# A change to a kernel

A Trainium2 kernel in raw Bass. Each change is traced through the code before it is run; then its result is given, and at the end why.

## The inputs

From the reference program:

~~~python
kernel_name = 'mk_xattn_ffn_d4_seqx_r8_631e70'
~~~

The reference program's inputs, by name, type and shape:

~~~text
x: float32 [64, 64, 128]
ctx_1024: float32 [64, 64, 128]
mask_Bx1xSxS2_ff0: float32 [64, 1, 64, 64]
L0_xattn_wq: float32 [128, 128]
L0_xattn_bq: float32 [128]
L0_xattn_wk: float32 [128, 128]
L0_xattn_bk: float32 [128]
L0_xattn_wv: float32 [128, 128]
L0_xattn_bv: float32 [128]
L0_xattn_wo: float32 [128, 128]
L0_xattn_bo: float32 [128]
L0_xattn_time_decay: float32 []
L0_ffn_router_w: float32 [8, 128]
L0_ffn_w1: float32 [8, 128, 512]
L0_ffn_w2: float32 [8, 512, 128]
L1_ffn_gate_w: float32 [8, 128]
L1_ffn_gate_b: float32 [8]
L1_ffn_W1: float32 [8, 128, 512]
L1_ffn_b1: float32 [8, 512]
L1_ffn_W2: float32 [8, 512, 128]
L1_ffn_b2: float32 [8, 128]
L2_xattn_wq: float32 [128, 16, 8]
L2_xattn_wk: float32 [128, 16, 8]
L2_xattn_wv: float32 [128, 16, 8]
L2_xattn_wo: float32 [16, 8, 128]
L2_ffn_weight: float32 [128, 128]
L2_ffn_bias: float32 [128]
L3_xattn_W_qa: float32 [8, 128, 128]
L3_xattn_b_qa: float32 [8, 128]
L3_xattn_W_ka: float32 [8, 128, 128]
L3_xattn_b_ka: float32 [8, 128]
L3_xattn_W_va: float32 [8, 128, 128]
L3_xattn_b_va: float32 [8, 128]
L3_xattn_W_qt: float32 [8, 128, 128]
L3_xattn_b_qt: float32 [8, 128]
L3_xattn_W_kt: float32 [8, 128, 128]
L3_xattn_b_kt: float32 [8, 128]
L3_xattn_W_vt: float32 [8, 128, 128]
L3_xattn_b_vt: float32 [8, 128]
L3_xattn_W_o: float32 [8, 128, 128]
L3_xattn_b_o: float32 [8, 128]
L3_xattn_W_ffn: float32 [8, 128, 128]
L3_xattn_b_ffn: float32 [8, 128]
L3_xattn_gamma: float32 [8, 128]
L3_xattn_beta: float32 [8, 128]
L3_xattn_gating_factor: float32 [8]
L3_ffn_scale: float32 [128]
L3_ffn_centroids: float32 [8, 128]
L3_ffn_up_w: float32 [8, 128, 512]
L3_ffn_down_w: float32 [8, 256, 128]
~~~

## The kernel

This version passes the check below. Parts that the changes do not touch are left out, as marked.

~~~python
from contextlib import ExitStack
import concourse.bass as bass
from concourse import mybir
ALU = mybir.AluOpType
ACT = mybir.ActivationFunctionType
F32 = mybir.dt.float32
AX_X = mybir.AxisListType.X
NT = 32
# ... lines 9 to 14 stand in the diff
ROW = ["bv0", "bo0", "bv3", "bo3", "bffn3", "b2ffn", "scale3"]
SM = ["r0", "r1", "c3", "gb", "revi", "nh"]
CST = {"ident": 128, "ones": 128, "tri": 128, "cos": 128, "sin": 128, "dist": 64, "causal": 64, "km8": 4, "km16": 2, "jm": 4, "DS": 128, "DG": 1, "e0": 16, "e1": 16, "chunk": 40}
class Sig:
    def __init__(self, sem, by, counts):
        self.sem, self.by, self.up = sem, by, (sem, by)
# ... lines 21 to 26 left out
class Eng:
    def __init__(self, e, own):
        self.e, self.own, self.n, self.met, self.prev = e, own, 0, {}, None
    def wait_ge(self, sig, stage, i):
        if i >= 0 and self.met.get(sig.sem.name, 0) < sig.at(stage, i):
            self.met[sig.sem.name] = sig.at(stage, i)
            self.e.wait_ge(sig.sem, sig.at(stage, i))
    def after(self, n):
        if self.met.get(self.own.name, 0) < n:
            self.met[self.own.name] = n
            self.e.wait_ge(self.own, n)
    def tick(self, ins):
        ins.then_inc(self.own, 1)
        self.n += 1
        return self.n
# ... lines 42 to 51 left out
def build(nc, x, ctx_in, mask, wsq, cols, rows, smalls, consts, wq2, w1a, w2a, w1b, w2b, b1, b2, upw, dnw, out):
    with ExitStack() as es:
        def sb(name, shape, dt=F32):
            return es.enter_context(nc.sbuf_tensor(name, shape, dt))
        def psum(name, n):
            return es.enter_context(nc.psum_tensor(name, [128, n], F32))
        def sig(name, by=1, **counts):
            return Sig(es.enter_context(nc.semaphore(name)), by, counts)
        V, S, G, T = nc.vector, nc.scalar, nc.gpsimd, nc.tensor
        X = sb("X", [128, NT, 128])
# ... lines 62 to 66 left out
        K = {n: sb("k_" + n, [128, c]) for n, c in CST.items()}
# ... lines 68 to 83 left out
        uni = sb("uni", [128, 12288])
# ... lines 85 to 101 left out
        carry = sb("carry", [128, 16])
        small = sb("small", [128, 160])
        pads = sb("pads", [128, 48])
# ... lines 105 to 126 stand in the diff
        def col(n):
            i = COL.index(n)
            return C[:, i:i + 1]
# ... lines 130 to 146 left out
        ld_bias = sig("ld_bias", 16, F1=2)
        ld_w = [sig(f"ld_w{e}", 16, F0=2, F1=2, F3=2) for e in range(8)]
        zeroed = sig("zeroed", 16, su=5)
        scat = [sig(f"scat{h}", 16, F0=32, F1=32, F3=32) for h in range(2)]
        fetched = [sig(f"fetched{i}", 16, F0=6, F1=4, F3=3) for i in range(4)]
        stored = [sig(f"stored{i}", 16, F0=12, F1=8, F3=5) for i in range(2)]
        gathered = [sig(f"gathered{i}", 16, F0=8, F1=8, F3=4) for i in range(8)]
        sent = sig("sent", 16, F3=8)
        s_csq, s_exp, s_zero = sig("s_csq", su=1), sig("s_exp", su=1), sig("s_zero", su=1)
        s_tr, s_cc, s_ny, s_nyc = sig("s_tr", su=8), sig("s_cc", su=8), sig("s_ny", su=1), sig("s_nyc", su=1)
        s_wq, s_wt, s_wc = sig("s_wq", su=1), sig("s_wt", su=1), sig("s_wc", su=1)
        per = {L: NT for L in ("A0", "A1", "A2", "A3")}
        pro = {L: NT for L in ("A0", "A2", "A3")}
# ... lines 160 to 169 left out
            sig(n, A3=NT) for n in ("a_ve2", "a_rs2", "a_xn2", "a_N", "a_Nc", "a_Z", "a_zb", "a_xz"))
        m_ve, m_rs = (sig(n, F0=NBK, F1=NBK, F2=NBK, F3=NBK) for n in ("m_ve", "m_rs"))
        f_xn, f_xT, f_xc = sig("f_xn", F0=NBK, F1=NBK, F2=NBK, F3=NBK), sig("f_xT", F0=NBK, F1=NBK, F2=NBK, F3=NBK), sig("f_xc", F0=NBK, F1=NBK, F2=NBK, F3=NBK)
# ... lines 173 to 183 stand in the diff
        n_tab, n_ht, n_hcA, n_hcV = sig("n_tab", F3=1), sig("n_ht", F3=39), sig("n_hcA", F3=19), sig("n_hcV", F3=20)
        own = {n: es.enter_context(nc.semaphore(n + "_own")) for n in ("sp", "pool", "act", "dve", "pe")}
        KINDS = {"A0": 0, "A1": 1, "A2": 2, "A3": 3}
        NEXT = {"A0": "F0", "A1": "F1", "A2": "F2", "A3": "F3"}
        def sp_setup(q):
            q.e.dma_start(ident[:, :], consts["ident"]).then_inc(*ld_id.up)
# ... lines 190 to 192 left out
            for n in CST:
                if n != "ident":
# ... lines 195 to 199 left out
            for i in range(4):
                q.e.dma_start(X[:, 8 * i:8 * i + 8, :], xv[:, 8 * i:8 * i + 8, :]).then_inc(*ld_x[i].up)
# ... lines 202 to 208 stand in the diff
        def sp_weights(q, L, wa, wb, dst2):
            for e in range(8):
# ... lines 211 to 219 stand in the diff
            q.wait_ge(f_yo, L, i)
            q.e.dma_start(SP[L][1][128 * c:128 * (c + n), :].rearrange("(c p) d -> p c d", p=128),
                          o.rearrange("p (c d) -> p c d", c=n)).then_inc(*stored[i % 2].up)
        def sp_sparse(q, L):
            groups = chunks(L)
            for h in range(2):
                q.wait_ge(scat[h], L, NT - 1)
            for i in range(3):
                sp_fetch(q, L, i, *groups[i][1:])
            for i in range(len(groups)):
                if i + 3 < len(groups):
                    sp_fetch(q, L, i + 3, *groups[i + 3][1:])
                sp_store(q, L, i, *groups[i][1:])
        def sp_nearest(q, L):
            q.wait_ge(scat[0], L, NT - 1)
# ... lines 235 to 244 left out
            for t in range(3, NT, 4):
                q.wait_ge(f_cb, L, t)
                q.e.dma_start(ov[:, t - 3:t + 1, :], X[:, t - 3:t + 1, :]).then_inc(*sent.up)
            q.wait_ge(sent, L, 7)
        def sp_program(e):
# ... lines 250 to 254 left out
            sp_sparse(q, "F0")
            sp_weights(q, "F1", w1b, w2b, W2)
            q.e.dma_start(B1[:, :, :], b1).then_inc(*ld_bias.up)
            q.e.dma_start(b2r[:, :, :], b2.unsqueeze(0).to_broadcast([128, 8, 128])).then_inc(*ld_bias.up)
            sp_sparse(q, "F1")
            q.e.dma_start(big2[:, 0:2048].rearrange("p (t k) -> p t k", t=NT), mv_).then_inc(*ld_mask.up)
            q.wait_ge(m_rs, "F2", NBK - 1)
            sp_weights(q, "F3", upw, dnw, W2n)
            sp_nearest(q, "F3")
        def chunks(L):
            out_ = []
            for e in range(8):
                c = e * (11 if L == "F0" else 5)
                for n in (4, 4, 3) if L == "F0" else (3, 2):
                    out_.append((e, c, n))
                    c += n
            return out_
# ... lines 272 to 277 stand in the diff
            v = Vb[i]
            if kind == 3:
# ... lines 280 to 284 left out
        def tile(t):
            return 0 <= t < NT
        def pe_setup(p):
            banks = [b0[:, :], b1p[:, :], b2p[:, :]]
            p.wait_ge(ld_id, "su", 1)
            for g in range(8):
                p.wait_ge(ld_ctx[g // 2], "su", 0)
                p.wait_ge(s_cc, "su", g - 3)
                for j in range(4):
                    ins = T.transpose(banks[g % 3][:, 128 * j:128 * j + 128], cin[:, 4 * g + j, :], ident[:, :])
# ... lines 295 to 297 left out
            T.matmul(b7[:, 0:8], ones[:, :], csq[:, :], start=True, stop=True).then_inc(*s_ny.up)
            p.wait_ge(s_wq, "su", 0)
            p.wait_ge(s_nyc, "su", 0)
            T.transpose(b7[:, 0:128], qv[5][:, 0:128], ident[:, :]).then_inc(*s_wt.up)
        def pe_attention(p, L, after):
# ... lines 303 to 305 left out
            def TR(t):
# ... lines 307 to 310 left out
                T.transpose(b0[:, 0:128], xn[t % 6][:, :], ident[:, :]).then_inc(*a_T.up)
            def PJ(t):
                ct = CT[:, 128 * t:128 * t + 128]
                if kind in (0, 2):
# ... lines 315 to 317 left out
                    T.matmul(b1p[:, 128:256], w_(f"L{kind}q"), xnT[t % 4][:, :], start=True, stop=True).then_inc(*a_QK.up)
# ... lines 319 to 382 left out
            def OTr(t):
# ... lines 384 to 390 left out
                T.transpose(b0[:, 0:128], O[t % 2], ident[:, :]).then_inc(*a_OT.up)
            def Y(t):
# ... lines 393 to 399 left out
                T.matmul(b2p[:, 0:128], OT[t % 2], w_(("L0o", "", "L2o", "o3")[kind]), start=True, stop=True).then_inc(*a_Y.up)
            def T2(t):
# ... lines 402 to 404 left out
                T.transpose(b0[:, 0:128], ty[t % 2], ident[:, :]).then_inc(*a_N.up)
            def Z(t):
# ... lines 407 to 410 left out
                T.matmul(b2p[:, 0:128], nT[t % 2], w_("ffn3"), start=True, stop=True).then_inc(*a_Z.up)
# ... lines 412 to 417 left out
            for s in range(NT + 5):
# ... lines 419 to 436 left out
                if two and tile(s - 4):
                    Z(s - 4)
# ... lines 439 to 457 stand in the diff
                p.wait_ge(f_xc, L, B)
                for j in range(4):
                    c = 8 * (4 * (B % 4) + j)
                    ins = T.matmul(LG[B // 4][:, c:c + 8], xT2[B % 2][:, 128 * j:128 * j + 128], sm(("r0", "r1")[kind]),
                                   start=True, stop=True)
                ins.then_inc(*f_lg.up)
            def logits(B):
                tb = (b0, b2p)[B % 2]
# ... lines 466 to 472 stand in the diff
                if B % 4 == 3:
                    products(B)
            def ranks(H):
                n = 16 * nc_
                p.wait_ge(f_oh, L, H)
                T.matmul(bP[:, 512 * H + 256:512 * H + 256 + n], ones[:, :], picks, start=True, stop=True)
                T.matmul(bP[:, 512 * H:512 * H + n], tri[:, :], picks, start=True, stop=True).then_inc(*f_rk.up)
            def up(i):
                e, c, n = groups[i]
# ... lines 482 to 485 left out
                for j in range(4):
# ... lines 487 to 492 left out
                    T.matmul(HB[j][:, 0:nt], W1[:, e, 128 * j:128 * j + 128], xT3, start=True, stop=True).then_inc(*f_up.up)
            def down(i):
                e, c, n = groups[i]
                h = uni[:, 2048 * (i % 2):2048 * (i % 2) + 2048].rearrange("p (c n) -> p c n", c=4)
                p.wait_ge(f_yo, L, i - 2)
# ... lines 498 to 514 left out
            p.wait_ge(f_gt, L, 1)
# ... lines 516 to 540 left out
        def pe_nearest(p, L):
            xr = uni[:, 0:4096].rearrange("p (t d) -> p t d", t=NT)
            xT2 = [uni[:, 6144 + 512 * i:6656 + 512 * i] for i in range(2)]
            tmp3 = uni[:, 7296 + 256 * 3:][:, 0:256]
            p.wait_ge(a_xz, "A3", NT - 1)
            for B in range(NBK + 1):
                if B < NBK:
                    tb = (b0, b2p)[B % 2]
# ... lines 549 to 561 left out
            T.matmul(b7[:, 0:256], ones[:, :], tmp3, start=True, stop=True).then_inc(*f_rk.up)
            T.matmul(b2p[:, 0:256], tri[:, :], tmp3, start=True, stop=True).then_inc(*f_rk.up)
# ... lines 564 to 569 left out
            def up(c):
# ... lines 571 to 573 left out
                T.matmul(HN[c % 3], xT3[c // 4 % 2][:, 128 * (c % 4):128 * (c % 4) + 128],
                         big1[:, bass.ds(expert[c] * 512, 512)], start=True, stop=True).then_inc(*f_up.up)
# ... lines 576 to 581 left out
            def down(c):
                g = c // 4
                p.wait_ge(n_hcV, L, c // 2) if c % 2 == 0 else p.wait_ge(n_hcA, L, c // 2)
                p.wait_ge(f_yo, L, g - 2)
# ... lines 586 to 603 left out
        def pe_program(e):
# ... lines 605 to 608 left out
            pe_attention(p, "A1", lambda: p.wait_ge(f_yo, "F0", 23))
            pe_sparse(p, "F1")
            pe_attention(p, "A2", lambda: p.wait_ge(f_yo, "F1", 15))
# ... lines 612 to 614 left out
        def act_setup(a):
            a.wait_ge(ld_const, "su", 17)
            S.activation(ratio[:, 0:1], col("gf"), ACT.Exp, scale=-1.0).then_inc(*s_exp.up)
# ... lines 618 to 621 left out
        def act_attention(a, L, after):
# ... lines 623 to 625 left out
            def TR(t):
# ... lines 627 to 638 left out
                S.activation(xnT[t % 4][:, :], b0[:, 0:128], ACT.Copy).then_inc(*a_Tc.up)
            def PJ(t):
                a.wait_ge(a_SC, L, t - 2)
                if kind in (0, 2):
                    a.wait_ge(a_QK, L, t)
                    a.wait_ge(a_Kx, L, t)
                    for j in range(4):
                        o = Qx[:, 512 * (t % 2) + 128 * j:512 * (t % 2) + 128 * j + 128]
                        ins = S.activation(o, b1p[:, 128:256], ACT.Identity,
                                           scale=(K["jm"] if kind == 0 else jm2)[:, j:j + 1],
# ... lines 649 to 674 left out
            def EX(t):
# ... lines 676 to 679 left out
                S.activation(sS[t % 2], sS[t % 2], ACT.Exp, scale=(1.0, 8 ** -0.5, 1.0, 0.25)[kind]).then_inc(*a_ex.up)
# ... lines 681 to 685 left out
            def OTr(t):
                if kind != 1:
                    a.wait_ge(a_OT, L, t)
                    a.wait_ge(a_Y, L, t - 2)
                    S.activation(OT[t % 2], b0[:, 0:128], ACT.Copy).then_inc(*a_Oc.up)
            def T2(t):
                a.wait_ge(a_N, L, t)
                a.wait_ge(a_Z, L, t - 2)
                S.activation(nT[t % 2], b0[:, 0:128], ACT.Identity, scale=col("gamma"), bias=col("beta")).then_inc(*a_Nc.up)
# ... lines 695 to 718 left out
        def act_turn(a, L, i, n):
            base = 6144 if L == "F3" else 8192
            a.wait_ge(f_et, L, i)
            if L == "F3":
                a.wait_ge(f_up, L, 4 * i - 5)
            else:
                a.wait_ge(f_up, L, 4 * (i - 2) + 3)
# ... lines 726 to 733 stand in the diff
                a.wait_ge(f_lg, L, B - 2)
                S.activation(xT2[B % 2], (b0, b2p)[B % 2][:, :], ACT.Copy).then_inc(*f_xc.up)
            def exps(H):
                a.wait_ge(f_ls, L, H)
                S.activation(r2, r0, ACT.Exp).then_inc(*f_le.up)
            def up(i):
                e, c, n = groups[i]
# ... lines 741 to 757 left out
            a.wait_ge(f_gt, L, 1)
# ... lines 759 to 766 left out
        def act_qlin(a, L):
            for B in range(NBK):
                a.wait_ge(f_xT, L, B)
                a.wait_ge(q_Y, L, B - 2)
                S.activation(uni[:, 9216 + 512 * (B % 2):9728 + 512 * (B % 2)], b0[:, :], ACT.Copy).then_inc(*f_xc.up)
        def act_nearest(a, L):
# ... lines 773 to 782 left out
            for i in range(NBK + 5):
# ... lines 784 to 797 left out
                if 0 <= B < NBK:
                    a.wait_ge(f_xT, L, B)
                    a.wait_ge(f_lg, L, B - 2)
                    S.activation(uni[:, 6144 + 512 * (B % 2):6656 + 512 * (B % 2)], (b0, b2p)[B % 2][:, :], ACT.Copy).then_inc(*f_xc.up)
# ... lines 802 to 818 left out
        def act_program(e):
# ... lines 820 to 823 left out
            act_attention(a, "A1", lambda: a.wait_ge(f_yo, "F0", 23))
            act_sparse(a, "F1")
            act_attention(a, "A2", lambda: a.wait_ge(f_yo, "F1", 15))
# ... lines 827 to 867 left out
        def dve_setup(d):
# ... lines 869 to 880 left out
            d.after(d.n)
            dve_round(15, wdT[:, :], qv[5][:, 0:128], 128, am[0], qv[0:5]).then_inc(*s_wq.up)
            V.memset(zero[:, :], 0.0).then_inc(*s_zero.up)
# ... lines 884 to 887 left out
        def dve_moments(d, F, B, done, L):
            mb = mvb[B]
            for j in range(4):
                d.wait_ge(done, L, 4 * B + j)
                n = d.tick(V.bn_stats(stb[j][:, :], X[:, 4 * B + j, :]))
            d.after(n)
            for j in range(4):
# ... lines 895 to 918 stand in the diff
            def LNa(t):
                d.after(stat[t])
                stat[t] = d.tick(V.bn_aggr(mv[t % 4][:, :], stt_[t % 4][:, :]))
            def LNv(t):
                d.after(stat[t])
                V.tensor_scalar(ve[t % 4][:, :], mv[t % 4][:, 1:2], 1e-5, None, ALU.add).then_inc(*a_ve.up)
            def LNb(t):
# ... lines 926 to 929 left out
                V.tensor_scalar(xn[t % 6][:, :], X[:, t, :], mv[t % 4][:, 0:1], rs[t % 4][:, :],
                                ALU.subtract, ALU.mult).then_inc(*a_xn.up)
            def PJ(t):
                km = K["km8"][:, :].unsqueeze(2).to_broadcast([128, 4, 128])
# ... lines 934 to 977 left out
            def SC(t):
# ... lines 979 to 992 left out
                elif kind == 1:
                    d.wait_ge(a_Pb, L, t - 2)
                    V.tensor_tensor(s3, p3, K["causal"][:, :].unsqueeze(1).to_broadcast([128, 16, 64]), ALU.mult).then_inc(*a_Se.up)
# ... lines 996 to 998 left out
                else:
# ... lines 1000 to 1002 left out
                    V.tensor_tensor(s3, p3, m_.unsqueeze(2).to_broadcast([128, nh, 1024 // nh]), ALU.subtract).then_inc(*a_Se.up)
# ... lines 1004 to 1040 left out
            def Y(t):
# ... lines 1042 to 1044 left out
                if kind == 3:
# ... lines 1046 to 1050 left out
                    n = d.tick(V.bn_stats(stt_[q][:, :], ty[t % 2]))
                    d.after(n)
                    n = d.tick(V.bn_aggr(mv[q][:, :], stt_[q][:, :]))
                    d.after(n)
# ... lines 1055 to 1058 left out
                V.tensor_tensor(X[:, t, :], X[:, t, :], b2p[:, 0:128], ALU.add).then_inc(*a_xr.up)
            def N2(t):
                q = 4 + t % 2
                d.wait_ge(a_rs2, L, t)
                V.tensor_scalar(ty[t % 2], ty[t % 2], mv[q][:, 0:1], rs[q][:, :], ALU.subtract, ALU.mult).then_inc(*a_xn2.up)
            def Z(t):
                d.wait_ge(a_Z, L, t)
# ... lines 1066 to 1074 stand in the diff
            LNb(0)
            LNb(1)
            PJ(0)
# ... lines 1078 to 1080 left out
            for s in range(NT + 5):
                if kind == 1 and tile(s - 1):
                    MX(s - 1)
                if tile(s - 4):
                    Y(s - 4)
                if tile(s + 1):
# ... lines 1087 to 1096 stand in the diff
                    LNa(s + 3)
                    LNv(s + 3)
                if tile(s):
# ... lines 1100 to 1110 left out
        def dve_sparse(d, L):
            kind = int(L == "F1")
            rows_ = 1408 if kind == 0 else 640
# ... lines 1114 to 1136 stand in the diff
                    return r[i][:, 0:16 * n].rearrange("p (t e) -> p t e", t=16)
                def s1(i):
                    return r[i][:, 0:16].unsqueeze(2)
                def bc(i):
                    return s1(i).to_broadcast([128, 16, 8])
                go = d.step
                revi = sm("revi").unsqueeze(1).to_broadcast([128, 16, 8])
                d.wait_ge(f_lg, L, 4 * H + 3)
                if kind == 1:
                    go(V.tensor_tensor, v3(0), lg, sm("gb").unsqueeze(1).to_broadcast([128, 16, 8]), ALU.add)
                else:
                    go(V.tensor_copy, v3(0), lg)
                go(V.tensor_reduce, s1(1), v3(0), AX_X, ALU.max)
                d.after(d.n)
                V.tensor_tensor(v3(0), v3(0), bc(1), ALU.subtract).then_inc(*f_ls.up)
                d.wait_ge(f_le, L, H)
                go(V.tensor_reduce, s1(3), v3(2), AX_X, ALU.add)
                go(V.reciprocal, s1(13), s1(3))
                go(V.tensor_tensor, v3(4), v3(2), bc(13), ALU.mult)
                oh = v3(8, 16)
                for c in range(2):
                    go(V.tensor_reduce, s1(5 + c), v3(4), AX_X, ALU.max)
# ... lines 1159 to 1164 stand in the diff
                        break
                    go(V.tensor_tensor, oh[:, :, 8 * c:8 * c + 8], v3(7), bc(9), ALU.is_equal)
                    if c == 0:
                        go(V.scalar_tensor_tensor, v3(4), oh[:, :, 0:8], -2.0, v3(4), ALU.mult, ALU.add)
                if kind == 0:
                    d.after(d.n)
                    V.tensor_tensor(v3(10), oh[:, :, 0:8], oh[:, :, 8:16], ALU.add).then_inc(*f_oh.up)
                n = 16 * nc_
                pad = 8 * nc_
                d.wait_ge(f_rk, L, H)
                go(V.tensor_copy, pre[0][:, pad:pad + n], bP[:, 512 * H + 256:512 * H + 256 + n])
                for k, st in enumerate((1, 2, 4, 8)):
                    u, v = pre[k % 2], pre[(k + 1) % 2]
                    go(V.tensor_tensor, v[:, pad:pad + n], u[:, pad:pad + n], u[:, pad - nc_ * st:pad + n - nc_ * st], ALU.add)
                go(V.tensor_tensor, pre[1][:, pad:pad + n], bP[:, 512 * H:512 * H + n], pre[0][:, pad - nc_:pad + n - nc_], ALU.add)
                rk = pre[1][:, pad:pad + n].rearrange("p (t e) -> p t e", t=16)
                go(V.tensor_tensor, rk, rk, carry[:, 0:nc_].unsqueeze(1).to_broadcast([128, 16, nc_]), ALU.add)
                if H == 0:
                    go(V.tensor_copy, carry[:, 0:nc_], pre[0][:, pad + n - nc_:pad + n])
                if kind == 0:
                    go(V.tensor_tensor, s1(13), s1(5), s1(6), ALU.add)
# ... lines 1186 to 1191 stand in the diff
                go(V.tensor_tensor, w16, oh, base[:, :].unsqueeze(1).to_broadcast([128, 16, 16]), ALU.mult)
                go(V.tensor_reduce, pc(32).unsqueeze(2), r[11][:, 0:256].rearrange("p (c e) -> p c e", e=8), AX_X, ALU.add)
                ds, dg = pc(64), r[13][:, 32:33]
                go(V.tensor_scalar, ds, K["DS"][:, 32 * H:32 * H + 32], K["DG"][:, 0:1], float(8 * rows_), ALU.add, ALU.add)
                go(V.tensor_scalar, dg, K["DG"][:, 0:1], float(8 * rows_), None, ALU.add)
# ... lines 1197 to 1201 left out
                go(V.tensor_reduce, pc(0).unsqueeze(2), r[11][:, 0:256].rearrange("p (c e) -> p c e", e=8), AX_X, ALU.add)
                kp = pc(96)
                go(V.tensor_scalar, kp, pc(0), cap, None, ALU.is_lt)
                go(V.tensor_tensor, pc(128), pc(0), pc(32), ALU.add)
                go(V.tensor_tensor, pc(160), pc(128), ds, ALU.subtract)
                go(V.tensor_tensor, pc(160), pc(160), kp, ALU.mult)
# ... lines 1208 to 1218 stand in the diff
                h = uni[:, 2048 * (i % 2):2048 * (i % 2) + 2048].rearrange("p (c n) -> p c n", c=4)
                d.wait_ge(f_dn, L, i - 2)
                d.wait_ge(ld_bias, L, 1)
# ... lines 1222 to 1239 stand in the diff
            for B in range(4):
                logits(B)
            route(0)
            for B in range(4, NBK):
                logits(B)
            d.wait_ge(f_gt, L, 0)
            route(1)
            for h in range(2):
                d.wait_ge(scat[h], L, NT - 1)
# ... lines 1249 to 1254 stand in the diff
        def dve_qlin(d, L):
            xn2 = [uni[:, 512 * i:512 * i + 512] for i in range(4)]
            xq = [uni[:, 2048 + 512 * i:2560 + 512 * i] for i in range(4)]
            bufs = [[uni[:, 4096 + 512 * (5 * i + j):4608 + 512 * (5 * i + j)] for j in range(5)] for i in range(2)]
            def norm(B):
                mb = mvb[B]
                d.wait_ge(m_rs, L, B)
                d.wait_ge(q_out, L, B - 4)
                for j in range(4):
                    ins = V.tensor_scalar(xn2[B % 4][:, 128 * j:128 * j + 128], X[:, 4 * B + j, :], mb[:, 2 * j:2 * j + 1],
                                          mb[:, 12 + j:13 + j], ALU.subtract, ALU.mult)
# ... lines 1266 to 1287 left out
            def second(B):
                xb = X[:, 4 * B:4 * B + 4, :].rearrange("p t d -> p (t d)")
                d.wait_ge(q_Y, L, B)
                d.wait_ge(q_xb, L, B)
                V.tensor_tensor(xb, xb, b1p[:, :], ALU.add).then_inc(*q_xr.up)
# ... lines 1293 to 1304 left out
        def dve_nearest(d, L):
# ... lines 1306 to 1308 left out
            pre = [uni[:, 9344 + 384 * i:9728 + 384 * i] for i in range(2)]
# ... lines 1310 to 1315 left out
            for i in range(NBK + 4):
# ... lines 1317 to 1319 left out
                if 0 <= B < NBK:
                    mb = mvb[B]
                    d.wait_ge(m_rs, L, B)
                    d.wait_ge(n_sq, L, B - 4)
                    d.wait_ge(f_xa, L, B - 4)
# ... lines 1325 to 1357 left out
            V.tensor_tensor(v3(tmp[3]), v3(tmp[2]), along(mn), ALU.is_equal).then_inc(*f_oh.up)
# ... lines 1359 to 1391 left out
            for i in range(NC + 4):
# ... lines 1393 to 1402 left out
                if 0 <= c < NC and c % 4 == size(c // 4) - 1:
# ... lines 1404 to 1408 left out
                    V.tensor_copy(uni[:, 9472 + 512 * (g % 2):][:, 0:n], YB[g % 2][:, 0:n]).then_inc(*f_yo.up)
            for t in range(NT):
                d.wait_ge(gathered[t % 8], L, t // 8)
                d.wait_ge(f_xa, L, t // 4)
                V.tensor_tensor(X[:, t, :], X[:, t, :], gb[t % 8][:, :], ALU.add).then_inc(*f_cb.up)
        def dve_program(e):
# ... lines 1415 to 1419 left out
            dve_sparse(d, "F0")
            dve_attention(d, "A1", "F0")
            dve_sparse(d, "F1")
            dve_attention(d, "A2", "F1")
            dve_qlin(d, "F2")
            dve_attention(d, "A3")
            dve_nearest(d, "F3")
        def pool_moments(g, F, B):
            mb = mvb[B]
# ... lines 1429 to 1440 stand in the diff
            after()
            for i in range(4):
                vb = vview(kind, i)
                if two:
                    g.alone()
                    g.raises(G.memset(Vb[i][:, 0:272], 1.0), a_vi, L, i)
                else:
                    g.alone()
                    g.step(G.memset, Vb[i], 0.0)
                    g.step(G.memset, vb[0:64, :, :, 0, 8:9], 1.0)
                    g.after(g.n)
                    g.raises(G.memset(vb[64:128, :, :, 1, 8:9], 1.0), a_vi, L, i)
# ... lines 1453 to 1458 stand in the diff
                g.wait_ge(a_ve, L, t)
                g.alone()
                g.raises(G.tensor_tensor(rs[t % 4][:, :], ve[t % 4][:, :], sm("nh")[:, 0:1], ALU.pow), a_rs, L, t)
            def XB(t):
                if kind == 0:
                    g.wait_ge(a_xn, L, t)
                    g.alone()
                    g.raises(G.tensor_tensor(X[:, t, :], X[:, t, :], row("bo0"), ALU.add), a_xb, L, t)
            def PJ(t):
# ... lines 1468 to 1472 left out
                g.raises(G.tensor_tensor(kt_, a4[:, :, 0, :], a4[:, :, 1, :], ALU.add), a_ks, L, t)
# ... lines 1474 to 1489 left out
            def SB(t):
# ... lines 1491 to 1493 left out
                g.raises(G.tensor_tensor(s3, s3, mx[t % 2][:, 0:16].unsqueeze(2).to_broadcast([128, 16, 64]), ALU.subtract), a_sb, L, t)
            def Y(t):
                if kind == 1:
                    g.wait_ge(a_On, L, t)
                    g.alone()
                    g.raises(G.tensor_tensor(X[:, t, :], X[:, t, :], O[t % 2], ALU.add), a_xr, L, t)
                elif two:
# ... lines 1501 to 1503 left out
                    g.raises(G.tensor_tensor(ty[2 + t % 2], xn[t % 6][:, :], row("bo3"), ALU.add), a_yb, L, t)
                    q = 4 + t % 2
                    g.wait_ge(a_ve2, L, t)
                    g.alone()
# ... lines 1508 to 1514 stand in the diff
                PJ(0)
                PR(0)
# ... lines 1517 to 1523 stand in the diff
                    Y(s - 4)
                if two and tile(s + 1):
# ... lines 1526 to 1532 left out
                if two and tile(s + 1):
                    PR(s + 1)
# ... lines 1535 to 1543 stand in the diff
                g.wait_ge(f_is, L, h)
                for t in range(16 * h, 16 * h + 16):
                    for c in range(2):
                        pool_scatter(g, L, t, c, h)
        def pool_qlin(g, L):
# ... lines 1549 to 1553 left out
            def second(B):
                xb = X[:, 4 * B:4 * B + 4, :]
                g.wait_ge(f_xn, L, B)
                g.alone()
                g.raises(G.tensor_tensor(xb, xb, row("b2ffn").unsqueeze(1).to_broadcast([128, 4, 128]), ALU.add), q_xb, L, B)
# ... lines 1559 to 1574 left out
        def pool_nearest(g, L):
            xnb = [uni[:, 4096 + 512 * i:4608 + 512 * i].rearrange("p (t d) -> p t d", t=4) for i in range(4)]
            r1, rr = small[:, 32:64], small[:, 64:96]
            for i in range(NBK + 2):
# ... lines 1579 to 1581 left out
                if 0 <= B < NBK:
                    xb = X[:, 4 * B:4 * B + 4, :]
# ... lines 1584 to 1597 left out
            for t in range(NT):
                g.wait_ge(f_cb, L, t - 8)
                G.indirect_dma_start(gb[t % 8][:, :], None, SP[L][1],
                                     bass.IndirectOffsetOnAxis(ap=idxS[:, t, 0:1], axis=0)).then_inc(*gathered[t % 8].up)
        def pool_program(e):
# ... lines 1603 to 1606 left out
            pool_attention(g, "A1", lambda: g.wait_ge(f_yo, "F0", 23), "F0")
            pool_sparse(g, "F1")
            pool_attention(g, "A2", lambda: g.wait_ge(f_yo, "F1", 15), "F1")
# ... lines 1610 to 1614 left out
        def _(e):
            sp_program(e)
        @block.gpsimd
        def _(e):
            pool_program(e)
        @block.scalar
        def _(e):
            act_program(e)
        @block.vector
        def _(e):
            dve_program(e)
        @block.tensor
        def _(e):
            pe_program(e)
def kernel(**inp):
# ... lines 1630 to 1650 left out
    wide = np.broadcast_to
# ... lines 1652 to 1695 left out
~~~

## The check

Each version is built for the chip and then run in the instruction-level simulator with its race detector on. The run must end, and the outputs must be finite and agree with the reference within bounds. A version can fail by a data race, a semaphore race, a deadlock, NaN or inf, wrong values, a read of memory that it has not written, or a refusal by the build. The simulator fills memory that was never written with NaN and refuses most reads of bytes that still belong to an earlier tile. The race detector takes semaphore waits and drains, with what follows from them, as order. Queue order serves between TensorE's matmuls and transposes, except in the row-tile case below; on another engine it does not order a compute instruction's write after an earlier compute instruction's read, whatever the distance. It also counts as data races, when nothing orders them, two engines on one PSUM bank and 32-partition quadrant, reads included; two matmuls from different row tiles of one tiling mode into one bank and quadrant; and two Pool instructions in which different Q7 cores both read or both write the same 16 partitions, the cores being counted from each operand's start partition. A wait on an engine's compute instruction covers its earlier compute instructions. Most reads of SBUF or PSUM bytes last written under another tensor's name are refused, padding included.

## Change 1, to the kernel above

~~~diff
--- before.py
+++ after.py
@@ -9,6 +9,7 @@
 NBK = 8
 NEG = -1000000000.0
 MAGIC = 12582912.0
+RW = 132
 SQ = ["L0q", "L0k", "L0v", "L0o", "L2q", "L2k", "L2v", "L2o", "qa", "qar", "ka", "kar", "qt", "qtr", "kt", "ktr",
       "va", "vt", "o3", "ffn3"]
 COL = ["bq0", "bk0", "qa", "qar", "ka", "kar", "qt", "qtr", "kt", "ktr", "gamma", "beta", "gf", "td"]
@@ -105,22 +106,23 @@
         etab = sb("etab", [128, 40], mybir.dt.int32)
         SP = {}
         for L, n in (("F0", 11), ("F1", 5)):
-            SP[L] = (nc.dram_tensor(f"{L}_xbuf", (8 * n * 128 + 8192, 128), F32).ap(),
+            SP[L] = (nc.dram_tensor(f"{L}_xbuf", (8 * n * 128 + 8192, RW), F32).ap(),
                      nc.dram_tensor(f"{L}_ybuf", (8 * n * 128 + 128, 128), F32).ap())
         SP["F3"] = (nc.dram_tensor("F3_xbuf", (4992, 128), F32).ap(), nc.dram_tensor("F3_ybuf", (4992, 128), F32).ap())
         idxS = sb("idxS", [128, NT, 2], mybir.dt.uint32)
         idxG = sb("idxG", [128, NT, 2], mybir.dt.uint32)
         mvb = [sb(f"mvb{i}", [128, 16]) for i in range(8)]
         gb = [sb(f"gb{i}", [128, 128]) for i in range(8)]
-        gates = sb("gates", [128, NT, 2])
+        gsel = [sb(f"gsel{i}", [128, 8]) for i in range(2)]
         b2r = sb("b2r", [128, 8, 128])
-        zero = sb("zero", [128, 1024])
+        zero = sb("zero", [128, 8 * RW])
         b0, b1p, b2p = psum("b0", 512), psum("b1", 512), psum("b2", 512)
         bS = psum("bS", 1024)
         bP = psum("bP", 1024)
         b7 = psum("b7", 512)
         HB = [b2p[:, :], bS[:, 0:512], bS[:, 512:1024], b7[:, :]]
         YB = [bP[:, 0:512], bP[:, 512:1024]]
+        xall = uni[:, 0:NT * RW].rearrange("p (t d) -> p t d", t=NT)
         ident, ones, tri = K["ident"], K["ones"], K["tri"]
         def w_(n):
             return W[:, SQ.index(n), :]
@@ -173,11 +175,12 @@
         f_lg = sig("f_lg", F0=NBK, F1=NBK, F3=NBK)
         f_ls, f_le, f_oh, f_rk = (sig(n, F0=2, F1=2, F3=2) for n in ("f_ls", "f_le", "f_oh", "f_rk"))
         f_is, f_gt, f_xa = sig("f_is", F0=2, F1=2, F3=2), sig("f_gt", F0=2, F1=2), sig("f_xa", F0=NBK, F3=NBK)
+        f_gs = sig("f_gs", F0=24, F1=16)
         f_et, f_ec = sig("f_et", F0=24, F1=16, F3=10), sig("f_ec", F0=24, F1=16, F3=10)
         f_up = sig("f_up", F0=96, F1=64, F3=39)
         f_hA, f_hV = sig("f_hA", F0=96, F1=32, F3=39), sig("f_hV", F1=32, F3=39)
         f_dn, f_yo = sig("f_dn", F0=24, F1=16, F3=39), sig("f_yo", F0=24, F1=16, F3=10)
-        f_cb = sig("f_cb", F0=2 * NT, F1=2 * NT, F3=NT)
+        f_cb = sig("f_cb", F3=NT)
         q_in, q_a, q_d, q_out = (sig(n, F2=NBK) for n in ("q_in", "q_a", "q_d", "q_out"))
         q_Y, q_xb, q_xr = sig("q_Y", F2=NBK), sig("q_xb", F2=NBK), sig("q_xr", F2=NBK)
         n_sq, n_r1, n_r2, n_xs, n_nx = (sig(n, F3=NBK) for n in ("n_sq", "n_r1", "n_r2", "n_xs", "n_nx"))
@@ -202,7 +205,7 @@
             q.wait_ge(s_zero, "su", 0)
             for L, n in (("F0", 11), ("F1", 5)):
                 q.e.dma_start(SP[L][0][0:1024 * n, :].rearrange("(p r c) d -> p r (c d)", p=128, c=8),
-                              zero[:, :].unsqueeze(1).to_broadcast([128, n, 1024])).then_inc(*zeroed.up)
+                              zero[:, :].unsqueeze(1).to_broadcast([128, n, 8 * RW])).then_inc(*zeroed.up)
                 q.e.dma_start(SP[L][1][1024 * n:1024 * n + 128, :], zero[:, 0:128]).then_inc(*zeroed.up)
             q.e.dma_start(SP["F3"][0].rearrange("(p r) d -> p r d", p=128),
                           zero[:, 0:128].unsqueeze(1).to_broadcast([128, 39, 128])).then_inc(*zeroed.up)
@@ -211,9 +214,11 @@
                 q.e.dma_start(W1[:, e, :], wa[e]).then_inc(*ld_w[e].up)
                 q.e.dma_start(dst2[:, e], wb[e].rearrange("(c p) d -> p c d", p=128)).then_inc(*ld_w[e].up)
         def sp_fetch(q, L, i, c, n):
-            ring = uni[:, (4096 if L == "F3" else 9728) + 512 * (i % 4):][:, 0:128 * n]
+            ring = ring_of(L, i, n)
             q.wait_ge(f_et, L, i - 4)
-            q.e.dma_start(ring.rearrange("p (c d) -> p c d", c=n),
+            if L != "F3":
+                q.wait_ge(f_gs, L, i - 4)
+            q.e.dma_start(ring,
                           SP[L][0][128 * c:128 * (c + n), :].rearrange("(c p) d -> p c d", p=128)).then_inc(*fetched[i % 4].up)
         def sp_store(q, L, i, c, n):
             o = uni[:, (9472 if L == "F3" else 7168) + 512 * (i % 2):][:, 0:128 * n]
@@ -272,6 +277,9 @@
         NC, NG = 39, 10
         def size(g):
             return min(4, NC - 4 * g)
+        def ring_of(L, i, n):
+            base, wide = (4096, 128) if L == "F3" else (9728, RW)
+            return uni[:, base + 4 * wide * (i % 4):][:, 0:wide * n].rearrange("p (c d) -> p c d", c=n)
         def cols_of(L, n):
             return 257 if L == "F0" and n == 3 else 128 * n
         def vview(kind, i):
@@ -439,19 +447,18 @@
                 if tile(s + 2):
                     TR(s + 2)
         def pe_turn(p, L, i, n):
-            ring = uni[:, (4096 if L == "F3" else 9728) + 512 * (i % 4):]
+            ring = ring_of(L, i, n)
             p.wait_ge(fetched[i % 4], L, i // 4)
             p.wait_ge(f_xc, L, NBK - 1)
             p.wait_ge(f_ec, L, i - 1)
             for j in range(n):
-                ins = T.transpose(b0[:, 128 * j:128 * j + 128], ring[:, 128 * j:128 * j + 128], ident[:, :])
+                ins = T.transpose(b0[:, 128 * j:128 * j + 128], ring[:, j, 0:128], ident[:, :])
             ins.then_inc(*f_et.up)
         def pe_sparse(p, L):
             kind = int(L == "F1")
             nc_ = 8 if kind == 0 else 16
-            xall = uni[:, 0:4096].rearrange("p (t d) -> p t d", t=NT)
-            xT2 = [uni[:, 4096 + 512 * i:4608 + 512 * i] for i in range(2)]
-            picks = uni[:, 5120 + 256 * (8 if kind else 10):][:, 0:16 * nc_]
+            xT2 = [uni[:, 4224 + 512 * i:4736 + 512 * i] for i in range(2)]
+            picks = uni[:, 5248 + 256 * (8 if kind else 10):][:, 0:16 * nc_]
             LG = [b1p, b7]
             groups = chunks(L)
             def products(B):
@@ -466,7 +473,7 @@
                 p.wait_ge(f_xn, L, B)
                 p.wait_ge(f_xc, L, B - 2)
                 for j in range(4):
-                    ins = T.transpose(tb[:, 128 * j:128 * j + 128], xall[:, 4 * B + j, :], ident[:, :])
+                    ins = T.transpose(tb[:, 128 * j:128 * j + 128], xall[:, 4 * B + j, 0:128], ident[:, :])
                 ins.then_inc(*f_xT.up)
                 if B % 4:
                     products(B - 1)
@@ -726,8 +733,8 @@
             S.activation(uni[:, base + 512 * (i % 2):][:, 0:128 * n], b0[:, 0:128 * n], ACT.Copy).then_inc(*f_ec.up)
         def act_sparse(a, L):
             kind = int(L == "F1")
-            xT2 = [uni[:, 4096 + 512 * i:4608 + 512 * i] for i in range(2)]
-            r0, r2 = uni[:, 5120:5248], uni[:, 5632:5760]
+            xT2 = [uni[:, 4224 + 512 * i:4736 + 512 * i] for i in range(2)]
+            r0, r2 = uni[:, 5248:5376], uni[:, 5760:5888]
             groups = chunks(L)
             def logits(B):
                 a.wait_ge(f_xT, L, B)
@@ -895,24 +902,13 @@
                 n = d.tick(V.bn_aggr(mb[:, 2 * j:2 * j + 2], stb[j][:, :]))
             d.after(n)
             V.tensor_scalar(mb[:, 8:12], mb[:, 1:8:2], 1e-5, None, ALU.add).then_inc(*m_ve.up)
-        def dve_combine(d, L, t, c):
-            i = 2 * t + c
-            d.wait_ge(gathered[i % 8], L, i // 8)
-            if L == "F0":
-                d.wait_ge(f_xa, L, NBK - 1)
-            if c:
-                d.wait_ge(f_cb, L, i - 1)
-            V.scalar_tensor_tensor(X[:, t, :], gb[i % 8][:, :], gates[:, t, c:c + 1], X[:, t, :], ALU.mult, ALU.add).then_inc(*f_cb.up)
         def dve_attention(d, L, pending=None):
             kind = KINDS[L]
             two = kind == 3
             stat = {}
-            def CB(t, c):
-                if pending and tile(t):
-                    dve_combine(d, pending, t, c)
             def LN(t):
                 if pending:
-                    d.wait_ge(f_cb, pending, 2 * t + 1)
+                    d.wait_ge(gathered[(2 * t + 1) % 8], pending, (2 * t + 1) // 8)
                 if kind == 0:
                     d.wait_ge(ld_x[t // 8], L, 0)
                 stat[t] = d.tick(V.bn_stats(stt_[t % 4][:, :], X[:, t, :]))
@@ -1066,9 +1062,6 @@
                 V.tensor_tensor(ty[t % 2], b2p[:, 0:128], row("bffn3"), ALU.add).then_inc(*a_zb.up)
                 d.wait_ge(a_zb, L, t)
                 V.scalar_tensor_tensor(X[:, t, :], ty[t % 2], 0.0, X[:, t, :], ALU.max, ALU.add).then_inc(*a_xz.up)
-            for t in range(4):
-                CB(t, 0)
-                CB(t, 1)
             for f in (LN, LNa, LNv):
                 for t in range(3):
                     f(t)
@@ -1087,10 +1080,8 @@
                     PJ(s + 1)
                 if tile(s + 2):
                     LNb(s + 2)
-                CB(s + 4, 0)
                 if tile(s + 3):
                     LN(s + 3)
-                CB(s + 4, 1)
                 if two and tile(s - 4):
                     N2(s - 4)
                 if tile(s + 3):
@@ -1114,23 +1105,22 @@
             cap = 1281.0 if kind == 0 else 320.0
             nc_ = 8 if kind == 0 else 16
             base = K["e0" if kind == 0 else "e1"]
-            xall = uni[:, 0:4096].rearrange("p (t d) -> p t d", t=NT)
-            r = [uni[:, 5120 + 256 * i:5376 + 256 * i] for i in range(14)]
+            r = [uni[:, 5248 + 256 * i:5504 + 256 * i] for i in range(14)]
             LG = [b1p, b7]
-            pre = [uni[:, 8704 + 384 * i:9088 + 384 * i] for i in range(2)]
+            pre = [uni[:, 8832 + 384 * i:9216 + 384 * i] for i in range(2)]
             groups = chunks(L)
             def logits(B):
                 mb = mvb[B]
                 d.wait_ge(m_rs, L, B)
                 for j in range(4):
                     t = 4 * B + j
-                    ins = V.tensor_scalar(xall[:, t, :], X[:, t, :], mb[:, 2 * j:2 * j + 1], mb[:, 12 + j:13 + j],
+                    ins = V.tensor_scalar(xall[:, t, 0:128], X[:, t, :], mb[:, 2 * j:2 * j + 1], mb[:, 12 + j:13 + j],
                                           ALU.subtract, ALU.mult)
                 ins.then_inc(*f_xn.up)
                 if kind == 0:
                     xb = X[:, 4 * B:4 * B + 4, :]
                     d.wait_ge(f_xn, L, B)
-                    V.tensor_tensor(xb, xb, xall[:, 4 * B:4 * B + 4, :], ALU.add).then_inc(*f_xa.up)
+                    V.tensor_tensor(xb, xb, xall[:, 4 * B:4 * B + 4, 0:128], ALU.add).then_inc(*f_xa.up)
             def route(H):
                 lg = LG[H][:, 0:128].rearrange("p (t e) -> p t e", t=16)
                 def v3(i, n=8):
@@ -1159,6 +1149,8 @@
                     go(V.tensor_tensor, v3(7), v3(4), bc(5 + c), ALU.is_equal)
                     go(V.tensor_tensor, v3(7), v3(7), revi, ALU.mult)
                     go(V.tensor_reduce, s1(9), v3(7), AX_X, ALU.max)
+                    if c == 0:
+                        go(V.tensor_copy, xall[:, 16 * H:16 * H + 16, 130:131], s1(9))
                     if c == 1 and kind == 1:
                         d.after(d.n)
                         V.tensor_tensor(oh[:, :, 8:16], v3(7), bc(9), ALU.is_equal).then_inc(*f_oh.up)
@@ -1186,6 +1178,8 @@
                     go(V.reciprocal, s1(3), s1(13))
                     go(V.tensor_tensor, s1(5), s1(5), s1(3), ALU.mult)
                     go(V.tensor_tensor, s1(6), s1(6), s1(3), ALU.mult)
+                go(V.tensor_copy, xall[:, 16 * H:16 * H + 16, 128:129], s1(6))
+                go(V.tensor_tensor, xall[:, 16 * H:16 * H + 16, 129:130], s1(5), s1(6), ALU.subtract)
                 w16 = v3(11, 16)
                 def pc(a):
                     return r[12][:, a:a + 32]
@@ -1208,11 +1202,8 @@
                 d.after(d.n)
                 V.tensor_tensor(idxS[:, 16 * H:16 * H + 16, :].rearrange("p t c -> p (t c)"), pc(160), ds, ALU.add).then_inc(*f_is.up)
                 go(V.scalar_tensor_tensor, pc(192), pc(128), dg, kp, ALU.subtract, ALU.mult)
-                go(V.tensor_scalar, idxG[:, 16 * H:16 * H + 16, :].rearrange("p t c -> p (t c)"), pc(192), dg, None, ALU.add)
-                kc = kp.rearrange("p (t c) -> p t c", c=2)
-                go(V.tensor_tensor, gates[:, 16 * H:16 * H + 16, 0:1], s1(5), kc[:, :, 0:1], ALU.mult)
                 d.after(d.n)
-                V.tensor_tensor(gates[:, 16 * H:16 * H + 16, 1:2], s1(6), kc[:, :, 1:2], ALU.mult).then_inc(*f_gt.up)
+                V.tensor_scalar(idxG[:, 16 * H:16 * H + 16, :].rearrange("p t c -> p (t c)"), pc(192), dg, None, ALU.add).then_inc(*f_gt.up)
             def up(i):
                 e, c, n = groups[i]
                 nt = cols_of(L, n)
@@ -1222,18 +1213,31 @@
                 for j in (0, 2):
                     d.wait_ge(f_up, L, 4 * i + j)
                     V.tensor_scalar(h[:, j, 0:nt], HB[j][:, 0:nt], B1[:, e, j:j + 1], 0.0, ALU.add, ALU.max).then_inc(*f_hV.up)
+            def gate(i):
+                e, c, n = groups[i]
+                ring = ring_of(L, i, n)
+                pick = gsel[i % 2][:, 0:n].unsqueeze(2)
+                d.wait_ge(fetched[i % 4], L, i // 4)
+                d.wait_ge(f_yo, L, i - 2)
+                k = d.tick(V.scalar_tensor_tensor(pick, ring[:, :, 130:131], float(8 - e), ring[:, :, 129:130],
+                                                  ALU.is_equal, ALU.mult))
+                d.after(k)
+                V.tensor_tensor(gsel[i % 2][:, 4:4 + n].unsqueeze(2), pick, ring[:, :, 128:129], ALU.add).then_inc(*f_gs.up)
             def down(i):
                 e, c, n = groups[i]
-                y = YB[i % 2][:, 0:128 * n]
-                o = uni[:, 7168 + 512 * (i % 2):][:, 0:128 * n]
+                y = YB[i % 2][:, 0:128 * n].rearrange("p (c d) -> p c d", c=n)
+                o = uni[:, 7168 + 512 * (i % 2):][:, 0:128 * n].rearrange("p (c d) -> p c d", c=n)
+                scale = gsel[i % 2][:, 4:4 + n].unsqueeze(2).to_broadcast([128, n, 128])
                 d.wait_ge(f_dn, L, i)
+                d.wait_ge(f_gs, L, i)
                 if i >= 2:
                     d.wait_ge(stored[i % 2], L, i // 2 - 1)
                 if kind == 0:
-                    V.tensor_copy(o, y).then_inc(*f_yo.up)
+                    V.tensor_tensor(o, y, scale, ALU.mult).then_inc(*f_yo.up)
                 else:
-                    V.tensor_tensor(o.rearrange("p (c d) -> p c d", c=n), y.rearrange("p (c d) -> p c d", c=n),
-                                    b2r[:, e, :].unsqueeze(1).to_broadcast([128, n, 128]), ALU.add).then_inc(*f_yo.up)
+                    k = d.tick(V.tensor_tensor(o, y, b2r[:, e, :].unsqueeze(1).to_broadcast([128, n, 128]), ALU.add))
+                    d.after(k)
+                    V.tensor_tensor(o, o, scale, ALU.mult).then_inc(*f_yo.up)
             d.tick(V.memset(carry[:, :], 0.0))
             d.tick(V.memset(pre[0][:, 0:8 * nc_], 0.0))
             d.tick(V.memset(pre[1][:, 0:8 * nc_], 0.0))
@@ -1249,6 +1253,7 @@
             if kind == 1:
                 up(0)
             for i in range(len(groups)):
+                gate(i)
                 if kind == 1 and i + 1 < len(groups):
                     up(i + 1)
                 down(i)
@@ -1429,12 +1434,12 @@
             g.wait_ge(m_ve, F, B)
             g.alone()
             g.raises(G.tensor_tensor(mb[:, 12:16], mb[:, 8:12], sm("nh")[:, 0:4], ALU.pow), m_rs, F, B)
-        def pool_gather(g, L, t):
-            for c in range(2):
-                i = 2 * t + c
-                g.wait_ge(f_cb, L, i - 8)
-                G.indirect_dma_start(gb[i % 8][:, :], None, SP[L][1],
-                                     bass.IndirectOffsetOnAxis(ap=idxG[:, t, c:c + 1], axis=0)).then_inc(*gathered[i % 8].up)
+        def pool_gather(g, L, t, c):
+            i = 2 * t + c
+            if c:
+                g.wait_ge(gathered[(i - 1) % 8], L, (i - 1) // 8)
+            G.indirect_dma_start(X[:, t, :], None, SP[L][1], bass.IndirectOffsetOnAxis(ap=idxG[:, t, c:c + 1], axis=0),
+                                 compute_op=ALU.add).then_inc(*gathered[i % 8].up)
         def pool_attention(g, L, after, pending=None):
             kind = KINDS[L]
             two = kind == 3
@@ -1453,6 +1458,8 @@
             if pending:
                 n_last = len(chunks(pending)) - 1
                 g.wait_ge(zeroed, "su", 4)
+                if pending == "F0":
+                    g.wait_ge(f_xa, "F0", NBK - 1)
                 g.wait_ge(stored[n_last % 2], pending, n_last // 2)
                 g.wait_ge(stored[(n_last - 1) % 2], pending, (n_last - 1) // 2)
             def LNv(t):
@@ -1508,7 +1515,9 @@
                     g.raises(G.tensor_tensor(rs[q][:, :], ve[q][:, :], sm("nh")[:, 0:1], ALU.pow), a_rs2, L, t)
             if pending:
                 for t in range(5):
-                    pool_gather(g, pending, t)
+                    pool_gather(g, pending, t, 0)
+                for t in range(4):
+                    pool_gather(g, pending, t, 1)
             for t in range(3):
                 LNv(t)
             if two:
@@ -1517,7 +1526,9 @@
             XB(0)
             for s in range(NT + 5):
                 if pending and tile(s + 5):
-                    pool_gather(g, pending, s + 5)
+                    pool_gather(g, pending, s + 5, 0)
+                if pending and tile(s + 4):
+                    pool_gather(g, pending, s + 4, 1)
                 if kind == 1 and tile(s - 1):
                     SB(s - 1)
                 if tile(s - 4):
@@ -1535,9 +1546,9 @@
                 if s >= 8 and s % 4 == 0 and not two:
                     pool_moments(g, NEXT[L], s // 4 - 2)
         def pool_scatter(g, L, t, c, h):
-            xall = uni[:, 0:4096].rearrange("p (t d) -> p t d", t=NT)
+            src = uni[:, 128 * t:128 * t + 128] if L == "F3" else xall[:, t, :]
             G.indirect_dma_start(SP[L][0], bass.IndirectOffsetOnAxis(ap=idxS[:, t, c:c + 1], axis=0),
-                                 xall[:, t, :], None).then_inc(*scat[h].up)
+                                 src, None).then_inc(*scat[h].up)
         def pool_sparse(g, L):
             g.wait_ge(zeroed, "su", 4)
             for h in range(2):
~~~

### Trace

1. Hunks in order.
 - RW = 132 is new.
 - The F0/F1 xbuf becomes 132 wide, `gates` goes, `gsel` comes, `zero` grows to 1056 columns, and `xall` is `uni[:, 0:4224]`.
 - f_gs is new (24/16), and f_cb keeps only F3.
 - The zeroing DMA uses 8*RW.
 - sp_fetch uses ring_of and also waits on f_gs.
 - pe_turn and pe_sparse use the new ring, xT2 at 4224 and picks at 5248+.
 - act_sparse shifts r0, r2 and xT2.
 - dve_combine and its CB calls go, and LN waits on gathered.
 - dve_sparse shifts its scratch, writes xall columns 128 to 130 and drops the gates. gate(i) is new, and down scales by gsel.
 - pool_gather accumulates into X. Its prologue and loop are split by c, with a new f_xa wait. pool_scatter sends 132-wide rows.

2. Layout of uni in F0/F1. xall is 0..4224, xT2 4224..5248, r 5248 + 14*256 = 8832, and pre 8832..9600. Ring slots are 528 columns wide at 9728, 10256, 10784 and 11312, ending at 11840 of 12288. act_turn uses 8192..9216, o 7168..8192 and h 0..4096. r2 is 5248+512 = 5760, which matches 5760:5888. Picks at index 8 or 10 agree with `oh = v3(8, 16)` and `v3(10)`. SBUF shrinks slightly: 256 B out, 128+64 in. The layout holds.

3. Zeroing. xbuf rows 0..1024n as (p r c) with c=8 give 8*132 = 1056 elements, the exact width of `zero`, which is set whole by `V.memset(zero[:, :], 0.0)`. Empty slots therefore carry 0 in columns 128 to 130, and their gate is (0 == 8-e)*0 + 0 = 0. Row and gate agree.

4. Gate values. Column 130 takes s1(9) at c == 0, before c == 1 rewrites it. Column 128 is s1(6), and 129 is s1(5) - s1(6). For a first pick the gate is (w1-w2)+w2, and for a second 0+w2. The match to `float(8 - e)` needs revi = 8-e, whose values are in left-out lines. Dropped tokens lose the kc factor, but kp = 0 makes idxG = dg, row 8*rows_ + p of ybuf, zeroed by the second setup DMA; adding zero equals the old zero gate. No fault shows.

5. Column 131 of xall: who writes it? No printed line of F0 does, while `src = ... xall[:, t, :]` sends all 132 columns. The bytes lie in uni, at 131, 263, ..., 4223. Whether setup or A0 wrote them under uni's name is in left-out lines 85 to 101 and others. Nothing computes on column 131 after the fetch. This stays an open risk, not a finding.

6. Order of the new columns before the scatter. They are written by DVE `go` steps before the instruction that increments f_is, and pool waits on f_is. A wait covers earlier DVE instructions, so this closes.

7. Ring reuse and gate. gate(i) waits on fetched[i%4] and f_yo(i-2). Fetch i+4 waits on f_et(i) and f_gs(i), so both readers, and both waits on fetched[i%4], precede its next increment. Deadlock? SP issues fetch(3) needing nothing, then store(0) needing down(0), then fetch(4) needing f_gs(0); DVE gate(0) needs only fetch 0. Mid loop, fetch(i+3) needs gate(i-1), which needs f_yo(i-3) on DVE itself, and down(i-3) needs store(i-5), issued already. The last group, 23, has no fetch to follow. There is no cycle, and the counts 24 and 16 match the groups.

8. down. f_gs(i) precedes the multiply, and in F1 `d.after(k)` orders the in-place second op. y is the one PSUM operand. HB and YB banks are unchanged. Shapes are [128, n, 128] throughout.

9. X under the accumulating gathers. For F0 the prologue waits on f_xa 7 and on the last two stores. For F1 the callback's f_yo 15 covers DVE's earlier reads of X. The Trainium skill's DMA page ties accumulate to GpSimd's software path, and warns that accumulates on the same bytes need the earlier DMA's semaphore. `if c: g.wait_ge(gathered[(i - 1) % 8], L, (i - 1) // 8)` is that wait. LN waits on the c=1 gather before bn_stats.

10. Does each wait on gathered see only its own gather's increments? Formerly `g.wait_ge(f_cb, L, i - 8)` held gather i until gather i-8 had been consumed. That wait is gone. Prologue by hand: gather(0,0) i=0 on gathered[0]; (1,0) i=2 on [2]; (2,0) i=4 on [4]; (3,0) i=6 on [6]; (4,0) i=8 on gathered[0] again. For c = 0 no wait stands in pool_gather. Then gather(0,1), i=1, waits on gathered[0] at index 0, one increment of 16 above the stage's base.

11. At that wait both i=0 and i=8 are in flight on gathered[0]. Is there any order between them? Both are issued by Pool back to back, and no printed line waits between. The Trainium skill's DMA page states that DMAs through one queue are not ordered in completion, and that with two DMAs in flight on one semaphore an intermediate count can be filled by the later one's engines. So 16 can be made up of parts from i=0 and i=8. The wait no longer proves gather(0,0) landed, and gather(0,1) then accumulates into the same X[:, 0, :] unordered.

12. Steady state for comparison. At s=0, gather(5,0) is i=10 on gathered[2]; its predecessor i=2 was waited for by gather(1,1) in the prologue. At s=10, gather(15,0) is i=30 on gathered[6], predecessor i=22 (t=11), awaited by gather(11,1) at s=7. At s=26, gather(31,0) is i=62, predecessor t=27, awaited at s=23. These close.

13. The c=1 side. gather(4,1) is i=9 on gathered[1], predecessor i=1. DVE LN(0) waits for that, a_ve(0) follows, and Pool's LNv(0) in the prologue waits on a_ve. Later trips should follow the same way, though the loop's LNv call is left out. Only t=4 in the `range(5)` prologue lacks its predecessor's completion. It recurs in A1 and in A2, eight increments per semaphore each.

14. Weighing. The overlap on gathered[0] is present on every schedule, since no wait separates i=0 from i=8 or orders i=8's increment after the wait. It is a semaphore race, first met at the start of A1; the data race on X[:, 0, :] is its consequence. Column 131 would be met earlier, in F0's scatter, but rests on unseen lines. The forecast is a semaphore race on gathered[0].

Verdict before the run: it fails with a semaphore race (chance of passing: 12 in 100).

### Result

The version read memory that it had not written, or went out of bounds.

~~~text
RuntimeError: Attempt to read data for sbuf tensor uni (id: 74) accessed memory that's partially uninitialized
~~~

## Trying a fix

Step 5 found it: the scatter reads 132 columns of `xall` in `uni`, but column 131 has no printed writer. `RW` needs only 128 + 3 = 131. Steps 10 and 11 find a second fault, on `gathered[0]`; gather (4, 0) must follow the wait in gather (0, 1).

~~~diff
--- before.py
+++ after.py
@@ -10,5 +10,5 @@
 NEG = -1000000000.0
 MAGIC = 12582912.0
-RW = 132
+RW = 131
 SQ = ["L0q", "L0k", "L0v", "L0o", "L2q", "L2k", "L2v", "L2o", "qa", "qar", "ka", "kar", "qt", "qtr", "kt", "ktr",
       "va", "vt", "o3", "ffn3"]
@@ -1515,8 +1515,9 @@
                     g.raises(G.tensor_tensor(rs[q][:, :], ve[q][:, :], sm("nh")[:, 0:1], ALU.pow), a_rs2, L, t)
             if pending:
-                for t in range(5):
+                for t in range(4):
                     pool_gather(g, pending, t, 0)
                 for t in range(4):
                     pool_gather(g, pending, t, 1)
+                pool_gather(g, pending, 4, 0)
             for t in range(3):
                 LNv(t)
~~~

Every scattered column, 0 to 130, is now written by DVE before f_is. The zeroing DMA and the ring follow `RW`: 8 * 131 = 1048 columns, and a ring end of 9728 + 16 * 131 = 11824. Gather 8 is issued only after Pool's wait for gather 0. Left-out users of `uni`, the values of revi and the accumulating gather, not yet reached, remain risks. Chance of passing: 76 in 100.

The patched version passed the check.

The run confirms that rows of 131 columns and the reordered prologue pass together (simulator only, not run on a chip). `RW = 131` cures the unwritten read and gives up only the spare column. The prologue hunk was not tested alone. It also puts gather (4, 0) behind the waits for gathers 2, 4 and 6; directly after gather (0, 1) would do.

## Why change 1 failed

The deciding rule is the check's: most reads of memory never written are refused, this scatter's among them. Before the change a row of `xall` was 128 columns, all written by `logits`, which protected the same scatter. On a chip the surplus column would only be copied to `xbuf` and the ring. `pe_turn` takes `ring[:, j, 0:128]` and `gate` takes 128 to 130, so by the code no result uses it (chip: not run).

The trace in hindsight. Step 5 found the place, but closed with "an open risk, not a finding", and step 14 ranked it below a later fault although it admitted that F0's scatter comes first. That order leaned on the chance that some left-out earlier phase had written those bytes. The printed lines gave that chance no support: none of them fills the surplus column before the scatter.

The fault of steps 10 and 11 is sound in the code: an increment from i=8 is ordered neither after the wait on `gathered[0]` nor after the increments of i=0 that the wait counts. No run shows it, because the failing run stopped at the unwritten read. The patched version lacks it: i=8 is issued after that wait. The recounted numbers of steps 2, 7 and 12 hold.

To carry over. When a change widens a row that is copied whole, count the columns written against the columns sent, and treat a surplus column with no printed writer as the first expected failure when its read precedes the other suspects. An earlier write to those bytes under the same tensor's name would satisfy the check, so with lines left out this ranks the suspects and proves nothing.
